# A change to a kernel

A Trainium2 kernel in Tile for eight cores. Each change is traced through the code before it is run; then its result is given, and at the end why.

## The inputs

From the reference program:

~~~python
kernel_name = 'mk_prb_d1_jaxref_r8_2837e1'
~~~

The reference program's inputs, by name, type and shape, before any split over the cores:

~~~text
L0_attn_hidden_states: bfloat16 [8, 512, 128]
L0_attn_Wq: bfloat16 [128, 128]
L0_attn_bq: bfloat16 [128]
L0_attn_Wk: bfloat16 [128, 128]
L0_attn_bk: bfloat16 [128]
L0_attn_Wv: bfloat16 [128, 128]
L0_attn_bv: bfloat16 [128]
L0_attn_Wo: bfloat16 [128, 128]
L0_attn_bo: bfloat16 [128]
L0_attn_Wpk: bfloat16 [128, 128]
L0_attn_bpk: bfloat16 [128]
L0_attn_Wpq: bfloat16 [128, 128]
L0_attn_bpq: bfloat16 [128]
L0_attn_rel_emb: bfloat16 [64, 128]
L0_attn_ln_g: bfloat16 [128]
L0_attn_ln_b: bfloat16 [128]
L0_ffn_router_w: bfloat16 [8, 128]
L0_ffn_w1_w: bfloat16 [8, 512, 128]
L0_ffn_w1_b: bfloat16 [8, 512]
L0_ffn_w2_w: bfloat16 [8, 128, 512]
L0_ffn_w2_b: bfloat16 [8, 128]
L0_ffn_wg_w: bfloat16 [8, 512, 128]
L0_ffn_wg_b: bfloat16 [8, 512]
~~~

## The kernel

This version passes the check below.

~~~python
import ml_dtypes
import numpy as np
import concourse.bass as bass
from concourse import mybir
BF = mybir.dt.bfloat16
F32 = mybir.dt.float32
ACTF = mybir.ActivationFunctionType
ALU = mybir.AluOpType
AX = mybir.AxisListType
NH, HD, S, H = 16, 8, 512, 128
E, F = 8, 512
SCALE = float(1.0 / np.sqrt(np.float32(24.0)))
BUCKET_POS = [32, 33, 34, 35, 36, 37, 38, 39, 40, 41, 42, 43, 44, 45, 46, 47, 48, 49, 50, 50, 51, 51, 52, 52, 53, 53,
              54, 54, 55, 55, 55, 56, 56, 56, 57, 57, 57, 58, 58, 58, 59, 59, 59, 59, 60, 60, 60, 60, 61, 61, 61, 61,
              61, 62, 62, 62, 62, 62]
BUCKET_NEG = [32, 31, 30, 29, 28, 27, 26, 25, 24, 23, 22, 21, 20, 19, 18, 17, 16, 15, 14, 14, 13, 13, 12, 12, 11, 11,
              10, 10, 9, 9, 9, 8, 8, 8, 7, 7, 7, 6, 6, 6, 5, 5, 5, 5, 4, 4, 4, 4, 3, 3, 3, 3, 3, 2, 2, 2, 2, 2, 1, 1,
              1, 1, 1, 1]
def bucket(delta):
    if delta >= 0:
        return BUCKET_POS[delta] if delta < len(BUCKET_POS) else 63
    return BUCKET_NEG[-delta] if -delta < len(BUCKET_NEG) else 0
UZ = 383
UY = 191
WZ = 368
WY = 176
GROUPS = [(0, 0), (0, 1), (1, 0), (1, 1)]
def make_consts():
    p = np.arange(128)
    h, d = p % 16, p // 16
    parts = {}
    parts["ident"] = np.eye(128)
    oh1 = np.zeros((128, UZ))
    for u in range(UZ):
        oh1[bucket(191 - u), u] = 1
    oh2 = np.zeros((128, UY))
    for u in range(UY):
        oh2[bucket(u - 95), u] = 1
    parts["oh1"] = oh1
    parts["oh2"] = oh2
    perm = np.zeros((128, 128))
    for i in range(128):
        perm[(i % 16) * 8 + i // 16, i] = 1
    parts["perm"] = perm
    n1 = 256 + UZ + UY
    for t in range(2):
        sb_, ra, rb = [], [], []
        for rot in range(2):
            sel = np.zeros((128, 128))
            r8 = np.zeros((128, 128))
            m63 = np.zeros((128, 128))
            m0 = np.zeros((128, 128))
            for i in range(128):
                if h[i] // 8 == t:
                    base = ((h[i] % 8) * 16 + 32 * rot) % 128
                    sel[i, base + d[i]] = 1
                    r8[i, base + 8] = 1
                    m63[i, base + 9: base + 12] = 1
                    m0[i, base + 12: base + 15] = 1
            sb_.append(sel)
            ra.append((r8, m63))
            rb.append((r8, m0))
        parts["S%d" % t] = np.concatenate([sb_[0], sb_[0], sb_[1], sb_[1]], 1)
        parts["A%d" % t] = np.concatenate([0 * sb_[0], ra[0][1], ra[1][1], ra[1][0]], 1)
        parts["B%d" % t] = np.concatenate([rb[0][0], rb[0][1], rb[1][1]], 1)
    row = p % 16
    mm = np.zeros((128, 128))
    ind = np.zeros((128, 256))
    k = np.arange(128)
    x = np.arange(256) - 64
    for i in range(128):
        r = row[i]
        if r < 8:
            mm[i] = 1
        elif 9 <= r <= 11:
            s = r - 9
            mm[i] = (k // 32 == s)
            ind[i] = (x >= 32 * s + 96)
        elif 12 <= r <= 14:
            s = r - 11
            mm[i] = (k // 32 == s)
            ind[i] = (x < 32 * s - 64)
    parts["mmid"] = mm
    parts["ind"] = ind
    parts["dmask"] = (15 - p[:, None] // 8 == np.arange(16)[None, :]).astype(np.float64)
    off = {}
    cur = 0
    cols = []
    for n, a in parts.items():
        off[n] = (cur, a.shape[1])
        cur += a.shape[1]
        cols.append(a)
    cb = np.concatenate(cols, 1).astype(ml_dtypes.bfloat16)
    cf = np.zeros((128, 3), np.float32)
    for par in range(2):
        cf[:, par] = ((p // 16) % 2 == par)
    cf[:, 2] = (row == 8)
    return cb, off, cf, n1
def make_buckets():
    q = np.arange(512).reshape(4, 128).T[:, :, None]
    d = q - np.arange(512)[None, None, :]
    tab = np.array([bucket(x) for x in range(-511, 512)])
    a = np.concatenate([tab[d + 511].reshape(128, 2048), np.tile(np.arange(64), (128, 1))], 1)
    return a.astype(ml_dtypes.bfloat16)
Z_MIN, Z_MAX = 1e-20, 1e33
def input_shard_spec():
    return {"L0_attn_hidden_states": (("core_a", "core_b", "hbm"), None, None)}
def ppos(c, q):
    if c == 0:
        return q + 64
    if c == 1:
        return q if q < 64 else (q + 704 if q < 320 else q + 256)
    if c == 2:
        return q + 1792 if q < 192 else (q + 1344 if q < 448 else q + 2048)
    return q + 1984
PIECES = [(0, 0, 512), (1, 0, 64), (1, 64, 320), (1, 320, 512), (2, 0, 192), (2, 192, 448), (2, 448, 512),
          (3, 0, 512)]
def kernel(tc, ins, outs):
    nc = tc.nc
    cbn, off, cfn, n1 = make_consts()
    cb_d = nc.inline_tensor(cbn, name="const_bf")
    cf_d = nc.inline_tensor(cfn, name="const_f32")
    ix_d = nc.inline_tensor(make_buckets(), name="const_buckets")
    g = {k.replace("L0_", ""): v for k, v in ins.items()}
    out = outs[0]
    with tc.sbuf_pool(name="sb", bufs=1) as sb, \
            tc.sbuf_pool(name="wk", bufs=3) as wk, \
            tc.sbuf_pool(name="pp", bufs=10) as pp, \
            tc.sbuf_pool(name="w2p", bufs=2) as w2p, \
            tc.sbuf_pool(name="wp", bufs=6) as wp, \
            tc.sbuf_pool(name="yp", bufs=2) as yp, \
            tc.sbuf_pool(name="zp", bufs=10) as zp, \
            tc.psum_pool(name="pu", bufs=4) as pu, \
            tc.tile_pool(name="dr", bufs=1, space=bass.MemoryType.DRAM) as dr, \
            tc.manual_schedule():
        def T(shape, dt, name):
            return sb.tile(shape, dt, name=name, tag=name)
        def unit():
            return pu.tile([128, 2, 512], F32, name="unit", tag="unit")
        def bank(dt=F32, n=512):
            return pu.tile([128, 2 * n], dt, name="unit", tag="unit")[:, 0:n]
        rel = T([64, 128], BF, "rel")
        xt = T([128, 4, 128], BF, "xt")
        cb = T([128, cbn.shape[1]], BF, "cb")
        cf = T([128, 3], F32, "cf")
        lng = T([64, 128], BF, "lng")
        lnb = T([64, 128], BF, "lnb")
        W = {n: T([128, 128], BF, n) for n in ["Wq", "Wk", "Wpk", "Wpq", "Wv", "Wo"]}
        cols = T([128, 4], BF, "cols")
        rows = T([1, 3, 128], BF, "rows")
        rwn = T([8, 128], BF, "rwn")
        b2 = T([8, 128], BF, "b2")
        bn_ = T([32, 2, 128], BF, "bn")
        nc.sync.dma_start(out=xt[:], in_=g["attn_hidden_states"][0].rearrange("(p c) d -> p c d", p=128))
        nc.scalar.dma_start(out=rel[:], in_=g["attn_rel_emb"][:, :])
        nc.sync.dma_start(out=cb[:, 0:n1], in_=cb_d[:, 0:n1])
        nc.scalar.dma_start(out=W["Wk"][:], in_=g["attn_Wk"][:, :])
        nc.gpsimd.dma_start(out=rwn[:], in_=g["ffn_router_w"][:, :])
        nc.gpsimd.dma_start(out=bn_[:, 0, :], in_=g["ffn_wg_b"].rearrange("e (c p) -> (e c) p", p=128))
        nc.gpsimd.dma_start(out=bn_[:, 1, :], in_=g["ffn_w1_b"].rearrange("e (c p) -> (e c) p", p=128))
        nc.scalar.dma_start(out=W["Wq"][:], in_=g["attn_Wq"][:, :])
        nc.scalar.dma_start(out=lng[:], in_=g["attn_ln_g"][None, :].to_broadcast([64, 128]))
        nc.scalar.dma_start(out=lnb[:], in_=g["attn_ln_b"][None, :].to_broadcast([64, 128]))
        nc.scalar.dma_start(out=W["Wpk"][:], in_=g["attn_Wpk"][:, :])
        nc.scalar.dma_start(out=W["Wpq"][:], in_=g["attn_Wpq"][:, :])
        ones = T([1, 512], BF, "ones")
        nc.vector.memset(ones[:], 1.0)
        onesq = T([128, 128], BF, "onesq")
        nc.vector.memset(onesq[:], 1.0)
        epsc = T([128, 8], F32, "epsc")
        nc.vector.memset(epsc[:], -0.5)
        warm = T([1, 1], F32, "warm")
        nc.scalar.activation(warm[:], epsc[0:1, 0:1], ACTF.Gelu)
        wT = {}
        def load_expert(e):
            for n in ("wg", "w1"):
                wT[n, e] = wp.tile([128, 1, 512], BF, name=n, tag=n)
                nc.sync.dma_start_transpose(wT[n, e][:], g["ffn_%s_w" % n][e])
            wT["w2", e] = wp.tile([128, 4, 128], BF, name="w2", tag="w2")
            nc.sync.dma_start_transpose(wT["w2", e][:], g["ffn_w2_w"][e])
        def C(n, rows_=128):
            o, w = off[n]
            return cb[0:rows_, o:o + w]
        rst = T([64, 6], F32, "rst")
        rmv = T([64, 2], F32, "rmv")
        st = T([128, 4, 6], F32, "st")
        mv = T([128, 4, 2], F32, "mv")
        rve = T([64, 1], F32, "rve")
        ve = T([128, 4], F32, "ve")
        rrs = T([64, 1], F32, "rrs")
        rs = T([128, 4], F32, "rs")
        for c in range(4):
            nc.vector.bn_stats(st[:, c, :], xt[:, c, :])
        for c in range(4):
            nc.vector.bn_aggr(mv[:, c, :], st[:, c, :])
        nc.vector.tensor_scalar(ve[:], mv[:, :, 1], 1e-5, None, op0=ALU.add)
        nc.gpsimd.tensor_tensor(out=rs[:], in0=ve[:], in1=epsc[:, 0:4], op=ALU.pow)
        nc.vector.bn_stats(rst[:], rel[:])
        nc.vector.bn_aggr(rmv[:], rst[:])
        nc.vector.tensor_scalar(rve[:], rmv[:, 1:2], 1e-5, None, op0=ALU.add)
        nc.gpsimd.tensor_tensor(out=rrs[:], in0=rve[:], in1=epsc[0:64, 0:1], op=ALU.pow)
        nc.gpsimd.dma_start(out=cols[:, 0:1], in_=g["attn_bq"][:, None])
        nc.gpsimd.dma_start(out=cols[:, 1:2], in_=g["attn_bk"][:, None])
        nc.gpsimd.dma_start(out=rows[:, 0, :], in_=g["attn_bpk"][None, :])
        nc.gpsimd.dma_start(out=rows[:, 1, :], in_=g["attn_bpq"][None, :])
        V1 = T([128, 4, 16, 32], BF, "V1")
        NBK = 4
        BKs = [T([128, 32 * 32 + 16], BF, "BK%d" % i) for i in range(NBK)]
        load_expert(0)
        nc.sync.dma_start(out=cb[:, n1:], in_=cb_d[:, n1:])
        load_expert(1)
        load_expert(2)
        nc.sync.dma_start(out=b2[:], in_=g["ffn_w2_b"][:, :])
        nc.sync.dma_start(out=cf[:], in_=cf_d[:, :])
        nc.sync.dma_start(out=W["Wv"][:], in_=g["attn_Wv"][:, :])
        nc.sync.dma_start(out=W["Wo"][:], in_=g["attn_Wo"][:, :])
        nc.sync.dma_start(out=cols[:, 2:3], in_=g["attn_bv"][:, None])
        nc.sync.dma_start(out=rows[:, 2, :], in_=g["attn_bo"][None, :])
        Wp = {}
        for n in ("Wk", "Wq"):
            Wp[n] = T([128, 128], BF, n + "p")
            nc.scalar.copy(Wp[n][:].rearrange("c (d h) -> c h d", d=8), W[n][:].rearrange("c (h d) -> c h d", d=8))
        xn = T([128, 4, 128], BF, "xn")
        for c in range(4):
            nc.vector.tensor_scalar(xn[:, c, :], xt[:, c, :], mv[:, c, 0:1], rs[:, c:c + 1],
                                    op0=ALU.subtract, op1=ALU.mult)
        pT2 = bank(BF, 1024)
        for c in range(4):
            nc.tensor.transpose(pT2[:, 128 * c:128 * c + 128], xt[:, c, :], C("ident"))
        nc.tensor.transpose(pT2[:, 512:520], rwn[:], C("ident", 8)[:, 0:8])
        nc.tensor.transpose(pT2[:, 520:552], bn_[:, 0, :], C("ident", 32)[:, 0:32])
        nc.tensor.transpose(pT2[:, 552:584], bn_[:, 1, :], C("ident", 32)[:, 0:32])
        pT = bank(BF, 1024)
        for c in range(4):
            nc.tensor.transpose(pT[:, 128 * c:128 * c + 128], xn[:, c, :], C("ident"))
        xnT = T([128, 512], BF, "xnT")
        xnN = T([128, 512], BF, "xnN")
        xnP = xnN[:].rearrange("p (a r) -> p r a", r=16)
        nc.vector.tensor_copy(xnT[:], pT[:, 0:512])
        xTr = T([128, 584], BF, "xTr")
        nc.scalar.copy(xTr[:], pT2[:, 0:584])
        nc.vector.tensor_copy(xnN[:].rearrange("q (p c) -> q p c", c=4),
                              pT[:, 0:512].rearrange("q (c p) -> q p c", c=4))
        re0 = T([64, 128], F32, "re0")
        nc.vector.tensor_scalar(re0[:], rel[:], rmv[:, 0:1], rrs[:, 0:1], op0=ALU.subtract, op1=ALU.mult)
        nc.vector.tensor_tensor(out=re0[:], in0=re0[:], in1=lng[:], op=ALU.mult)
        reb = T([64, 128], BF, "reb")
        nc.vector.tensor_tensor(out=reb[:], in0=re0[:], in1=lnb[:], op=ALU.add)
        rwT = xTr[:, 512:520]
        bgf = T([128, 64], F32, "bgf")
        nc.vector.tensor_copy(bgf[:], xTr[:, 520:584])
        lgt = T([128, 4, 8], F32, "lgt")
        mx = T([128, 4, 8], F32, "mx")
        ex = T([128, 4, 8], F32, "ex")
        gt = T([128, 4, 8], F32, "gt")
        gtb = T([128, 4, 8], BF, "gtb")
        pl = bank()
        for c in range(4):
            nc.tensor.matmul(pl[:, 8 * c:8 * c + 8], lhsT=xTr[:, 128 * c:128 * c + 128], rhs=rwT, start=True, stop=True)
        nc.tensor.matmul(pl[:, 32:40], lhsT=onesq[:], rhs=rwT, start=True, stop=True)
        lg = T([128, 5, 8], F32, "lg")
        nc.vector.tensor_copy(lg[:], pl[:, 0:40].rearrange("p (c e) -> p c e", c=5))
        mrs = T([128, 4], F32, "mrs")
        nc.vector.tensor_tensor(out=mrs[:], in0=mv[:, :, 0], in1=rs[:], op=ALU.mult)
        lg2 = T([128, 2, 4, 8], F32, "lg2")
        nc.vector.tensor_tensor(out=lg2[:, 0], in0=lg[:, 0:4, :], in1=rs[:, :, None].to_broadcast([128, 4, 8]),
                                op=ALU.mult)
        nc.vector.tensor_tensor(out=lg2[:, 1], in0=lg[:, 4:5, :].to_broadcast([128, 4, 8]),
                                in1=mrs[:, :, None].to_broadcast([128, 4, 8]), op=ALU.mult)
        nc.vector.tensor_tensor(out=lgt[:], in0=lg2[:, 0], in1=lg2[:, 1], op=ALU.subtract)
        for c in range(4):
            nc.vector.max(mx[:, c, :], lgt[:, c, :])
        nc.vector.tensor_tensor(out=ex[:], in0=lgt[:], in1=mx[:, :, 0:1].to_broadcast([128, 4, 8]), op=ALU.subtract)
        nc.scalar.activation(ex[:], ex[:], ACTF.Tanh, scale=0.5)
        nc.gpsimd.memset(V1[:], 1.0)
        for b in BKs:
            nc.gpsimd.memset(b[:], 0.0)
        def gates():
            sm = T([128, 4], F32, "sm")
            den = T([128, 4, 8], F32, "den")
            nc.vector.tensor_scalar(den[:], ex[:], -1.0, 1.0, op0=ALU.mult, op1=ALU.add)
            nc.vector.reciprocal(den[:], den[:])
            nc.vector.scalar_tensor_tensor(out=ex[:], in0=ex[:], scalar=1.0, in1=den[:], op0=ALU.add, op1=ALU.mult)
            nc.vector.reduce_sum(sm[:], ex[:], axis=AX.X)
            nc.vector.reciprocal(sm[:], sm[:])
            mk = T([128, 4, 8], F32, "mk")
            nc.vector.tensor_tensor(out=mk[:], in0=lgt[:], in1=mx[:, :, 1:2].to_broadcast([128, 4, 8]), op=ALU.is_ge)
            nc.vector.tensor_tensor(out=gt[:], in0=ex[:], in1=mk[:], op=ALU.mult)
            nc.vector.tensor_tensor(out=gt[:], in0=gt[:], in1=sm[:, :, None].to_broadcast([128, 4, 8]), op=ALU.mult)
            nc.vector.tensor_copy(gtb[:], gt[:])
        pE = T([128, UZ + UY], BF, "pE")
        pkE = pE[:, 0:UZ]
        pqE = pE[:, UZ:UZ + UY]
        p_d = dr.tile([128, UZ + UY], BF, name="p_d", tag="p_d")
        pcol = T([128, 2], F32, "pcol")
        reT = T([128, 64], BF, "reT")
        pos = T([64, 256], BF, "pos")
        def pos1():
            pr = bank(BF, 1024)
            nc.tensor.transpose(pr[:, 0:64], reb[:], C("ident", 64)[:, 0:64])
            yield
            nc.scalar.copy(reT[:], pr[:, 0:64])
        def pos2():
            ppo = bank()
            for i, n in enumerate(["Wpk", "Wpq"]):
                o = ppo[0:64, 128 * i:128 * i + 128]
                nc.tensor.matmul(o, lhsT=reT[:], rhs=W[n][:], start=True, stop=False)
                nc.tensor.matmul(o, lhsT=ones[:, 0:64], rhs=rows[:, i, :], start=False, stop=True)
            yield
            nc.scalar.copy(pos[:].rearrange("p (i d h) -> p i h d", i=2, d=8),
                           ppo[0:64, 0:256].rearrange("p (i h d) -> p i h d", i=2, d=8))
        def pos3():
            pe = unit()
            nc.tensor.matmul(pe[:, 0, 0:UZ], lhsT=pos[:, 0:128], rhs=C("oh1", 64), start=True, stop=True)
            nc.tensor.matmul(pe[:, 1, 0:UY], lhsT=pos[:, 128:256], rhs=C("oh2", 64), start=True, stop=True)
            yield
            nc.scalar.copy(pkE, pe[:, 0, 0:UZ])
            nc.scalar.copy(pqE, pe[:, 1, 0:UY])
            nc.sync.dma_start(out=p_d[:, :], in_=pE[:])
            nc.vector.tensor_copy(pcol[:, 0:1], pqE[:, UY - 1:UY])
            nc.vector.tensor_copy(pcol[:, 1:2], pqE[:, 0:1])
        colf = T([128, 4], F32, "colf")
        kp = T([128, 512], BF, "kp")
        qp = T([128, 512], BF, "qp")
        q_d = dr.tile([16, 128, 32], BF, name="q_d", tag="q_d")
        k_d = dr.tile([16, 128, 32], BF, name="k_d", tag="k_d")
        BQc = T([128, 16, 32], BF, "BQc")
        BKc = T([128, 16, 32], BF, "BKc")
        def kq1():
            pcl = bank()
            nc.tensor.matmul(pcl[:, 0:2], lhsT=C("perm"), rhs=cols[:, 0:2], start=True, stop=True)
            pqk = unit()
            nc.tensor.matmul(pqk[:, 1, :], lhsT=Wp["Wk"][:], rhs=xnP, start=True, stop=True)
            nc.tensor.matmul(pqk[:, 0, :], lhsT=Wp["Wq"][:], rhs=xnP, start=True, stop=True)
            yield
            nc.scalar.copy(colf[:, 0:2], pcl[:, 0:2])
            nc.scalar.activation(kp[:], pqk[:, 1, :], ACTF.Identity, bias=colf[:, 1:2])
            nc.scalar.activation(qp[:], pqk[:, 0, :], ACTF.Identity, bias=colf[:, 0:1])
            for d, a in ((k_d, kp), (q_d, qp)):
                nc.sync.dma_start(out=bass.AP(d[:, :, :].tensor, 15 * 4096, [[32, 128], [-4096, 16], [1, 32]]),
                                  in_=a[:].rearrange("p (r a) -> p r a", r=16))
        def fetch_qk():
            for dst, d in ((BKc, k_d), (BQc, q_d)):
                nc.sync.dma_start(out=dst[:].rearrange("p h a -> p (h a)"),
                                  in_=d[:, :, :].rearrange("r (d h) a -> (r d) (h a)", d=8))
        Z, ZZ = {}, {}
        def fetch(gi, j, eng):
            t, par = GROUPS[gi]
            h = 8 * t + par + 2 * j
            z = zp.tile([128, UZ + WY], BF, name="Z", tag="Z")
            eng.dma_start(out=z[:], in_=bass.AP(p_d[:, :].tensor, h * (UZ + UY),
                                                [[1, 16], [16 * (UZ + UY), 8], [1, UZ + WY]]))
            Z[gi, j] = z
            ZZ[gi, j] = z[:, UZ:UZ + WY]
        QB, QM, KA = {}, {}, {}
        qn = qp[:].rearrange("p (r a) -> p a r", r=16)
        kn = kp[:].rearrange("p (r a) -> p a r", r=16)
        KB, EX, EV = {}, {}, {}
        def drain(t, o, i, b):
            if t == 0:
                nc.scalar.activation(o, i, ACTF.Identity, bias=b)
            else:
                nc.vector.tensor_scalar(o, i, b, None, op0=ALU.add)
        def prepA(t):
            pc = bank()
            for rot in range(2):
                s = C("S%d" % t)[:, 256 * rot:256 * rot + 128]
                nc.tensor.matmul(pc[:, 2 * rot:2 * rot + 1], lhsT=s, rhs=pkE[:, 0:1], start=True, stop=True)
                nc.tensor.matmul(pc[:, 2 * rot + 1:2 * rot + 2], lhsT=s, rhs=pkE[:, UZ - 1:UZ], start=True, stop=True)
            yield
            KB[t] = T([128, 4], F32, "kb%d" % t)
            nc.vector.tensor_copy(KB[t][:], pc[:, 0:4])
        def prepX(t):
            e_ = T([128, 512], BF, "ex%d" % t)
            nc.vector.scalar_tensor_tensor(out=e_[:], in0=C("A%d" % t), scalar=pcol[:, 0:1], in1=C("S%d" % t),
                                           op0=ALU.mult, op1=ALU.add)
            nc.vector.scalar_tensor_tensor(out=e_[:, 0:384], in0=C("B%d" % t), scalar=pcol[:, 1:2],
                                           in1=e_[:, 0:384], op0=ALU.mult, op1=ALU.add)
            for i, v in enumerate(("up", "mid0", "mid1", "low")):
                EX[t, v] = e_[:, 128 * i:128 * i + 128]
        def prepB(t):
            ku = unit()
            nc.tensor.matmul(ku[:, 0, :], lhsT=C("S%d" % t)[:, 0:128], rhs=qn, start=True, stop=True)
            nc.tensor.matmul(ku[:, 1, :], lhsT=C("S%d" % t)[:, 384:512], rhs=qn, start=True, stop=True)
            yield
            for rot in range(2):
                qb = T([128, 640], BF, "QB%d%d" % (t, rot))
                nc.gpsimd.memset(qb[:, 0:64], 0.0)
                nc.gpsimd.memset(qb[:, 576:640], 0.0)
                drain(t, qb[:, 64:576], ku[:, rot, :], cf[:, 2:3])
                QB[t, rot] = qb
                qm = T([128, 2, 256], BF, "QM%d%d" % (t, rot))
                win = qb[:, 256 * rot:256 * rot + 256]
                win = bass.AP(win.tensor, win.offset, [list(win.ap[0]), [128, 2], [1, 256]])
                nc.gpsimd.tensor_tensor(out=qm[:], in0=win, in1=C("ind")[:, None, :].to_broadcast([128, 2, 256]),
                                        op=ALU.add)
                QM[t, rot] = qm
        def prepC(t):
            kl = unit()
            nc.tensor.matmul(kl[:, 0, :], lhsT=EX[t, "low"], rhs=kn, start=True, stop=True)
            nc.tensor.matmul(kl[:, 1, :], lhsT=EX[t, "up"], rhs=kn, start=True, stop=True)
            yield
            for i, v in enumerate(("low", "up")):
                EV[t, v] = T([128, 512], BF, "ka%s%d" % (v, t))
                b = KB[t][:, 2:3] if v == "low" else KB[t][:, 1:2]
                drain(t, EV[t, v][:], kl[:, i, :], b)
        def prepD(t):
            km = unit()
            nc.tensor.matmul(km[:, 0, :], lhsT=EX[t, "mid0"], rhs=kn, start=True, stop=True)
            nc.tensor.matmul(km[:, 1, :], lhsT=EX[t, "mid1"], rhs=kn, start=True, stop=True)
            yield
            for rot in range(2):
                e_ = T([128, 512], BF, "kam%d%d" % (t, rot))
                nc.vector.tensor_tensor(out=e_[:].rearrange("p (c k) -> p c k", c=4),
                                        in0=km[:, rot, :].rearrange("p (c k) -> p c k", c=4),
                                        in1=C("mmid")[:, None, :].to_broadcast([128, 4, 128]), op=ALU.mult)
                EV[t, "mid%d" % rot] = e_
        def prepE(t, par, vs=("low", "up", "mid0", "mid1")):
            for v in vs:
                kk = T([128, 512], BF, "KA%s%d%d" % (v, t, par))
                nc.gpsimd.tensor_scalar(kk[:], EV[t, v][:], cf[:, par:par + 1], 1.0, op0=ALU.mult, op1=ALU.mult)
                KA[v, t, par] = kk
        def values():
            pv_ = bank()
            for c in range(4):
                nc.tensor.matmul(pv_[:, 128 * c:128 * c + 128], lhsT=xnN[:, 128 * c:128 * c + 128],
                                 rhs=W["Wv"][:], start=True, stop=True)
            yield
            nc.vector.tensor_copy(V1[:, :, :, 0:8], pv_[:].rearrange("p (c h d) -> p c h d", c=4, h=16))
        def far_base(gi, j, un):
            t, par = GROUPS[gi]
            def mm(o, c, v, rot, q0, q1, start):
                b = (32 * j + 32 * rot) % 128
                nc.tensor.matmul(o, lhsT=KA[v, t, par][b:b + 32, 128 * c:128 * c + 128],
                                 rhs=QB[t, rot][b:b + 32, 64 + q0:64 + q1], start=start, stop=True,
                                 skip_group_check=True, tile_position=(b, 0))
            return [lambda: mm(un[:, 0, 0:320], 0, "low", 1, 192, 512, True),
                    lambda: mm(un[:, 1, 192:512], 3, "up", 0, 0, 320, True),
                    lambda: mm(un[:, 0, 320:512], 1, "low", 1, 320, 512, False),
                    lambda: mm(un[:, 1, 0:192], 2, "up", 0, 0, 192, False)]
        def expand(gi, j, n):
            hh = 8 * GROUPS[gi][0] + GROUPS[gi][1] + 2 * j
            BQ = wk.tile([128, 16, 32], BF, name="BQ", tag="BQ")
            nc.vector.tensor_tensor(out=BQ[:], in0=BQc[:, hh, None, :].to_broadcast([128, 16, 32]),
                                    in1=C("dmask")[:, :, None].to_broadcast([128, 16, 32]), op=ALU.mult)
            BK = BKs[n % NBK]
            nc.gpsimd.tensor_tensor(out=BK[:, 0:1024].rearrange("p (a x) -> p a x", a=32)[:, :, 16:32],
                                    in0=BKc[:, hh, :, None].to_broadcast([128, 32, 16]),
                                    in1=C("dmask")[:, None, :].to_broadcast([128, 32, 16]), op=ALU.mult)
            return BQ, BK
        def mid_base(gi, j, un):
            t, par = GROUPS[gi]
            g0 = 32 * j
            g1 = (32 * j + 32) % 128
            def mm(o, c, v, rot, rhs, start):
                b = g1 if rot else g0
                nc.tensor.matmul(o, lhsT=KA[v, t, par][b:b + 32, 128 * c:128 * c + 128], rhs=rhs, start=start,
                                 stop=False, skip_group_check=True, tile_position=(b, 0))
            qa = QM[t, 0][g0:g0 + 32]
            qb = QM[t, 1][g1:g1 + 32]
            ba = QB[t, 0][g0:g0 + 32]
            bb = QB[t, 1][g1:g1 + 32]
            return [lambda: mm(un[:, 0, 0:64], 1, "up", 0, ba[:, 64:128], True),
                    lambda: mm(un[:, 1, 448:512], 2, "low", 1, bb[:, 64 + 448:64 + 512], True),
                    lambda: mm(un[:, 0, 64:256], 0, "mid0", 0, qa[:, 0, 64:256], False),
                    lambda: mm(un[:, 1, 0:256], 2, "mid1", 1, qb[:, 0, :], False),
                    lambda: mm(un[:, 0, 256:512], 1, "mid0", 0, qa[:, 1, :], False),
                    lambda: mm(un[:, 1, 256:448], 3, "mid1", 1, qb[:, 1, 0:192], False)]
        def mid_c2p(gi, j, BQ, un):
            for o in range(-64, 192, 16):
                for b in range(2):
                    c0 = 1 if o < 0 and b == 0 else 2 * b
                    c1 = 3 if o >= 128 and b == 1 else 2 * b + 2
                    ov = un[:, b, :].rearrange("p (c x) -> p c x", c=2)[:, c0 - 2 * b:c1 - 2 * b, o + 64:o + 80]
                    a0 = 8 * c0 + o // 16
                    n = c1 - c0
                    rhs = BQ[:, :, a0:a0 + 8 * (n - 1) + 1:8].rearrange("p r c -> p c r")
                    nc.tensor.matmul(ov, lhsT=Z[gi, j][:, 176 - o:176 - o + 128], rhs=rhs, start=False, stop=False,
                                     skip_group_check=True)
        def mid_p2c(gi, j, BK, un):
            for c in range(4):
                for i in range(2):
                    for s in range(4):
                        lo, hi = 32 * s - 64, 32 * s + 96
                        lo = max(lo, 0) if c == 0 else lo
                        hi = min(hi, 128) if c == 3 else hi
                        a = 32 * (8 * c + 2 * s + i) + (16 if i == 0 else 0)
                        col = 256 * (c % 2) + lo + 64
                        y = lo - 32 * s - 16 * i + 80
                        nc.tensor.matmul(un[32 * s:32 * s + 32, c // 2, col:col + hi - lo], lhsT=BK[:, a:a + 32],
                                         rhs=ZZ[gi, j][:, y:y + hi - lo], start=False, stop=(i == 1),
                                         skip_group_check=True, tile_position=(0, 32 * s))
        def head_step(gi, j, ops_, Ps):
            j2 = (j + 2) % 4
            uf, um = unit(), unit()
            of, om = far_base(gi, j2, uf), mid_base(gi, j, um)
            for i in range(6):
                if i < 4:
                    of[i]()
                om[i]()
            yield
            p = Ps[j2][:]
            nc.scalar.activation(bass.AP(p.tensor, p.offset + 256, [list(p.ap[0]), [1536, 2], [1, 512]]), uf[:],
                                 ACTF.Exp, scale=SCALE)
            yield
            BQ, BK = ops_
            mid_c2p(gi, j, BQ, um)
            mid_p2c(gi, j, BK, um)
            p = Ps[j][:]
            nc.scalar.activation(bass.AP(p.tensor, p.offset, [list(p.ap[0]), [768, 4], [1, 256]]),
                                 um[:].rearrange("p b (c x) -> p (b c) x", c=2), ACTF.Exp, scale=SCALE)
        czs = {}
        def pv(gi, Pd):
            t, par = GROUPS[gi]
            pvb = bank()
            for c, q0, q1 in PIECES:
                for j in range(4):
                    h = 8 * t + par + 2 * j
                    a = ppos(c, q0)
                    nc.tensor.matmul(pvb[32 * j:32 * j + 32, q0:q1], lhsT=V1[:, c, h, :],
                                     rhs=Pd[j][:, a:a + q1 - q0], start=(c == 0), stop=(c == 3),
                                     skip_group_check=True, tile_position=(0, 32 * j))
            czs[gi] = T([128, 512], BF, "cz%d" % gi)
            nc.vector.tensor_copy(czs[gi][:], pvb)
        rall = T([128, 4, 4, 4], F32, "rall")
        ctxN = T([128, 4, 2, 4, 2, 8], BF, "ctxN")
        def norm(gi):
            t, par = GROUPS[gi]
            pt = bank(BF, 1024)
            for c in range(4):
                nc.tensor.transpose(pt[:, 128 * c:128 * c + 128], czs[gi][:].rearrange("p (x c) -> p c x", c=4)[:, c],
                                    C("ident"))
            v = pt[:, 0:512].rearrange("p (c j r) -> p c j r", c=4, j=4)
            nc.vector.reciprocal(rall[:, gi], v[:, :, :, 8])
            nc.vector.tensor_tensor(out=ctxN[:, :, t, :, par, :], in0=v[:, :, :, 0:8],
                                    in1=rall[:, gi, :, :, None].to_broadcast([128, 4, 4, 8]), op=ALU.mult)
        def zcheck():
            ok = T([128, 2, 64], F32, "ok")
            cnt = T([128, 1], F32, "cnt")
            cntb = T([128, 1], BF, "cntb")
            r = rall[:].rearrange("p g c j -> p (g c j)")
            nc.vector.tensor_scalar(ok[:, 0], r, 1.0 / Z_MAX, None, op0=ALU.is_ge)
            nc.vector.scalar_tensor_tensor(out=ok[:, 1], in0=r, scalar=1.0 / Z_MIN, in1=ok[:, 0],
                                           op0=ALU.is_le, op1=ALU.mult)
            nc.vector.reduce_sum(cnt[:], ok[:, 1], axis=AX.X)
            nc.vector.tensor_copy(cntb[:], cnt[:])
            yield
            pc = bank()
            nc.tensor.matmul(pc[0:1, 0:1], lhsT=cntb[:], rhs=onesq[:, 0:1], start=True, stop=True)
            nc.vector.tensor_scalar(flag[:], pc[0:1, 0:1], 8191.5, None, op0=ALU.is_lt)
        flag = T([1, 1], mybir.dt.int32, "flag")
        def exact_attention(dst, src):
            def big(dt=BF):
                return pp.tile([128, 2560 if dt == BF else 1280], dt, name="P", tag="P")
            ix = big()
            nc.sync.dma_start(out=ix[:, 0:2112], in_=ix_d[:, :])
            idx = ix[:, 0:2048].rearrange("p (c k) -> p c k", c=4)
            Sc = [big(F32)[:, 0:1024].rearrange("p (c k) -> p c k", c=2) for _ in range(2)]
            tm = [big(F32)[:, 0:1024].rearrange("p (c k) -> p c k", c=2) for _ in range(2)]
            mask_ = big()
            mask = mask_[:, 0:2048].rearrange("p (c k) -> p c k", c=4)
            ramp = mask_[:, 2048:2176].bitcast(F32)
            nc.vector.tensor_copy(ramp, ix[:, 2048:2112])
            Pe = big()[:, 0:2048].rearrange("p (c k) -> p c k", c=4)
            PT = big()[:, 0:2048].rearrange("p (c q) -> p c q", c=4)
            sm = big()
            qh, kh, pkT, pqT = sm[0:8, 0:512], sm[0:8, 512:1024], sm[0:8, 1024:1088], sm[0:8, 1088:1152]
            ctx = sm[:, 1152:1664].rearrange("p (c d) -> p c d", c=4)
            ctxTf = sm[:, 1664:2176]
            fl = sm[:, 2176:2560].bitcast(F32)
            c2 = big(F32)[:, 0:256].rearrange("p (c b) -> p c b", c=4)
            mxr, nb, rzr = fl[:, 0:4], fl[:, 4:8], fl[:, 8:12]
            with tc.For_i(0, NH, 1) as h:
                u = unit()
                sel = C("ident")[:, bass.ds(h, 8, 16)]
                nc.tensor.matmul(u[0:8, 0, :], lhsT=sel, rhs=qn, start=True, stop=True)
                nc.tensor.matmul(u[0:8, 1, :], lhsT=sel, rhs=kn, start=True, stop=True)
                nc.vector.tensor_copy(sm[0:8, 0:1024], u[0:8].rearrange("p b n -> p (b n)"))
                u = bank()
                for i in range(2):
                    nc.tensor.matmul(u[0:8, 64 * i:64 * i + 64], lhsT=pos[:, bass.ds(h + 128 * i, 8, 16)],
                                     rhs=C("ident", 64)[:, 0:64], start=True, stop=True)
                nc.vector.tensor_copy(sm[0:8, 1024:1152], u[0:8, 0:128])
                u = bank()
                for c in range(4):
                    nc.tensor.matmul(u[:, 64 * c:64 * c + 64], lhsT=qh[:, 128 * c:128 * c + 128], rhs=pkT,
                                     start=True, stop=True)
                nc.vector.tensor_copy(c2, u[:, 0:256].rearrange("p (c b) -> p c b", c=4))
                for i in range(2):
                    nc.vector.memset(Sc[i], 0.0)
                with tc.For_i(0, 64, 1) as b:
                    u = bank()
                    nc.tensor.matmul(u, lhsT=pqT[:, bass.ds(b, 1)].to_broadcast([8, 128]), rhs=kh,
                                     start=True, stop=True)
                    nc.vector.tensor_scalar(mask, idx, ramp[:, bass.ds(b, 1)], None, op0=ALU.is_equal)
                    for c in range(4):
                        nc.vector.scalar_tensor_tensor(out=tm[c // 2][:, c % 2], in0=u, scalar=c2[:, c, bass.ds(b, 1)],
                                                       in1=mask[:, c], op0=ALU.add, op1=ALU.mult)
                    for i in range(2):
                        nc.vector.tensor_tensor(out=Sc[i], in0=Sc[i], in1=tm[i], op=ALU.add)
                for i in range(2):
                    u = unit()
                    for cc_ in range(2):
                        nc.tensor.matmul(u[:, cc_, :], lhsT=qh[:, 128 * (2 * i + cc_):128 * (2 * i + cc_) + 128],
                                         rhs=kh, start=True, stop=True)
                    nc.vector.tensor_tensor(out=Sc[i], in0=Sc[i], in1=u[:], op=ALU.add)
                    nc.vector.reduce_max(mxr[:, 2 * i:2 * i + 2], Sc[i], axis=AX.X)
                nc.vector.tensor_scalar(nb, mxr, -SCALE, None, op0=ALU.mult)
                for c in range(4):
                    nc.scalar.activation(Pe[:, c], Sc[c // 2][:, c % 2], ACTF.Exp, scale=SCALE, bias=nb[:, c:c + 1])
                for kc in range(4):
                    u = bank(BF, 1024)
                    for c in range(4):
                        nc.tensor.transpose(u[:, 128 * c:128 * c + 128], Pe[:, c, 128 * kc:128 * kc + 128], C("ident"))
                    nc.vector.tensor_copy(PT[:, kc], u[:, 0:512])
                u = bank()
                for c in range(4):
                    for kc in range(4):
                        vh = V1[:, kc].rearrange("p h d -> p (h d)")[:, bass.ds(h * 32, 16)]
                        nc.tensor.matmul(u[:, 16 * c:16 * c + 16], lhsT=PT[:, kc, 128 * c:128 * c + 128], rhs=vh,
                                         start=(kc == 0), stop=(kc == 3), skip_group_check=True)
                uv = u[:, 0:64].rearrange("p (c d) -> p c d", c=4)
                nc.vector.reciprocal(rzr, uv[:, :, 8])
                nc.vector.tensor_tensor(out=ctx[:, :, bass.ds(h * 8, 8)], in0=uv[:, :, 0:8],
                                        in1=rzr[:, :, None].to_broadcast([128, 4, 8]), op=ALU.mult)
            u = bank(BF, 1024)
            for c in range(4):
                nc.tensor.transpose(u[:, 128 * c:128 * c + 128], ctx[:, c], C("ident"))
            nc.vector.tensor_copy(ctxTf, u[:, 0:512])
            u = bank()
            for c in range(4):
                o = u[:, 128 * c:128 * c + 128]
                nc.tensor.matmul(o, lhsT=ones[:, 0:128], rhs=brow[:], start=True, stop=False, skip_group_check=True)
                nc.tensor.matmul(o, lhsT=ctxTf.rearrange("p (x c) -> p c x", c=4)[:, c], rhs=W["Wo"][:],
                                 start=False, stop=True, skip_group_check=True)
            nc.vector.tensor_tensor(out=dst[:], in0=u.rearrange("p (c d) -> p c d", c=4), in1=src[:], op=ALU.add)
        acc = T([128, 4, 128], F32, "acc")
        att = T([128, 4, 128], F32, "att")
        ON_POOL = ()
        ON_ACT = (2,)
        def ffn_in(e, fc, hT):
            u = unit()
            nc.tensor.matmul(u[:, 0, :], lhsT=wT["wg", e][:, 0, 128 * fc:128 * fc + 128], rhs=xnT[:],
                             start=True, stop=True)
            nc.tensor.matmul(u[:, 1, :], lhsT=wT["w1", e][:, 0, 128 * fc:128 * fc + 128], rhs=xnT[:],
                             start=True, stop=True)
            yield
            y = wk.tile([128, 512], BF, name="y", tag="y")
            i = 4 * e + fc
            nc.scalar.activation(y[:], u[:, 0, :], ACTF.Gelu, bias=bgf[:, i:i + 1])
            if (e, fc) in ON_POOL:
                z = wk.tile([128, 512], BF, name="z", tag="z")
                nc.scalar.activation(z[:], u[:, 1, :], ACTF.Identity, bias=bgf[:, 32 + i:33 + i])
                nc.gpsimd.tensor_tensor(out=hT[:, fc, :], in0=z[:], in1=y[:], op=ALU.mult)
                return
            nc.vector.scalar_tensor_tensor(out=hT[:, fc, :], in0=u[:, 1, :], scalar=bgf[:, 32 + i:33 + i], in1=y[:],
                                           op0=ALU.add, op1=ALU.mult)
        def ffn_out(e, hT, last=None):
            u = bank()
            for c in range(4):
                for fc in range(4):
                    nc.tensor.matmul(u[:, 128 * c:128 * c + 128], lhsT=hT[:, fc, 128 * c:128 * c + 128],
                                     rhs=wT["w2", e][:, fc, :], start=(fc == 0), stop=(fc == 3),
                                     skip_group_check=True)
            yield
            if e in ON_ACT:
                ys = yp.tile([128, 4, 128], F32, name="ys", tag="ys")
                for c in range(4):
                    nc.scalar.activation(ys[:, c, :], u[:, 128 * c:128 * c + 128], ACTF.Copy, scale=gt[:, c, e:e + 1])
                nc.gpsimd.tensor_tensor(out=acc[:], in0=acc[:], in1=ys[:], op=ALU.add)
                return
            for c in range(4):
                nc.vector.scalar_tensor_tensor(out=last[c // 2][:, c % 2, :] if last else acc[:, c, :],
                                               in0=u[:, 128 * c:128 * c + 128], scalar=gt[:, c, e:e + 1],
                                               in1=(att if last else acc)[:, c, :], op0=ALU.mult, op1=ALU.add)
        def run(gen):
            for _ in gen:
                pass
        lag = []
        def step(gen):
            next(gen, None)
            if lag:
                run(lag.pop())
            lag.append(gen)
        def flush():
            while lag:
                run(lag.pop())
        def new_h():
            return w2p.tile([128, 4, 512], BF, name="hT", tag="hT")
        gT = T([8, 512], BF, "gT")
        def acc0a():
            pgt = bank(BF, 1024)
            for c in range(4):
                nc.tensor.transpose(pgt[0:8, 128 * c:128 * c + 128], gtb[:, c, :], C("ident"))
            yield
            nc.scalar.copy(gT[:], pgt[0:8, 0:512])
        def acc0b():
            pb2 = bank()
            for c in range(4):
                nc.tensor.matmul(pb2[:, 128 * c:128 * c + 128], lhsT=gT[:, 128 * c:128 * c + 128], rhs=b2[:],
                                 start=True, stop=True)
            yield
            nc.scalar.copy(acc[:], pb2.rearrange("p (c d) -> p c d", c=4))
            nc.gpsimd.tensor_tensor(out=acc[:], in0=acc[:], in1=xt[:], op=ALU.add)
        brow = T([1, 128], BF, "brow")
        ctxT = T([128, 512], BF, "ctxT")
        def outproj0():
            pb = bank()
            nc.tensor.matmul(pb[0:1, 0:128], lhsT=cols[:, 2:3], rhs=W["Wo"][:], start=True, stop=False)
            nc.tensor.matmul(pb[0:1, 0:128], lhsT=ones[:, 0:1], rhs=rows[:, 2, :], start=False, stop=True)
            yield
            nc.vector.tensor_copy(brow[:], pb[0:1, 0:128])
        def outproj1():
            pt = bank(BF, 1024)
            for c in range(4):
                nc.tensor.transpose(pt[:, 128 * c:128 * c + 128],
                                    ctxN[:, c].rearrange("p t j r d -> p (t j r d)"), C("ident"))
            yield
            nc.scalar.copy(ctxT[:], pt[:, 0:512])
        def outproj():
            po = bank()
            for c in range(4):
                o = po[:, 128 * c:128 * c + 128]
                nc.tensor.matmul(o, lhsT=ones[:, 0:128], rhs=brow[:], start=True, stop=False, skip_group_check=True)
                nc.tensor.matmul(o, lhsT=ctxT[:, 128 * c:128 * c + 128], rhs=W["Wo"][:], start=False, stop=True,
                                 skip_group_check=True)
            yield
            nc.vector.tensor_tensor(out=att[:], in0=po.rearrange("p (c d) -> p c d", c=4), in1=acc[:], op=ALU.add)
        def zfetch(gi):
            for j in range(4):
                fetch(gi, j, nc.sync)
        E_PRE = 6
        def plain(*fs):
            def gen():
                for f in fs:
                    f()
                return
                yield
            return gen
        side = {
            0: [pos1, kq1, plain(gates), pos2],
            1: [acc0a, acc0b, pos3, plain(lambda: prepX(0))],
            2: [lambda: prepA(0), None, lambda: prepB(0), lambda: prepC(0)],
            3: [None, lambda: prepD(0), None, None],
            4: [plain(lambda: prepE(0, 0)), None, None, None],
            5: [plain(lambda: expands(0)), None, None, None],
        }
        late = {0: [plain(lambda: prepE(0, 1, ("low", "up"))), values, plain(lambda: prepX(1))],
                1: [plain(lambda: prepE(0, 1, ("mid0", "mid1"))), lambda: prepA(1)],
                2: [lambda: prepB(1)],
                3: [lambda: prepC(1)],
                4: [lambda: prepD(1)],
                5: [plain(lambda: prepE(1, 0, ("low", "up")))],
                6: [plain(lambda: prepE(1, 0, ("mid0", "mid1")))],
                8: [plain(lambda: prepE(1, 1, ("low", "up"))), outproj0],
                9: [plain(lambda: prepE(1, 1, ("mid0", "mid1")))]}
        loads = {0: [lambda: load_expert(3), lambda: load_expert(4)],
                 1: [fetch_qk, lambda: load_expert(5), lambda: zfetch(0), lambda: zfetch(1)],
                 2: [], 3: [], 4: [], 5: []}
        heads = [(gi, j) for gi in range(4) for j in range(4)]
        exq, Pt = {}, {}
        def expands(n):
            exq[n] = expand(*heads[n], n)
        DEFER = 2
        held = []
        pend = None
        for e in range(E_PRE):
            hT = new_h()
            for fc in range(4):
                step(ffn_in(e, fc, hT))
                if fc == 2 and pend and e < E_PRE - DEFER + 1:
                    step(ffn_out(*pend))
                    pend = None
                f = side[e][fc]
                if f:
                    step(f())
            for f in loads[e]:
                f()
            if pend:
                held.append(pend)
            pend = (e, hT)
        load_expert(6)
        load_expert(7)
        Pt[0] = [pp.tile([128, 2560], BF, name="P", tag="P") for _ in range(4)]
        first = head_step(0, 0, exq[0], Pt[0])
        next(first)
        flush()
        next(first)
        held.append(pend)
        for i, hd in enumerate(held):
            late[i + 1].append(lambda hd=hd: ffn_out(*hd))
        for n, (gi, j) in enumerate(heads):
            if j == 0 and gi:
                Pt[gi] = [pp.tile([128, 2560], BF, name="P", tag="P") for _ in range(4)]
            if n + 1 < 16:
                expands(n + 1)
            run(head_step(gi, j, exq.pop(n), Pt[gi]) if n else first)
            for f in late.get(n, []):
                run(f())
            if gi >= 1 and j == 0:
                pv(gi - 1, Pt[gi - 1])
                if gi < 3:
                    zfetch(gi + 1)
            if gi >= 1 and j == 2:
                norm(gi - 1)
        mine = [T([128, 2, 128], BF, "mine%d" % i) for i in range(2)]
        every = [pp.tile([128, 2560], BF, name="P", tag="P")[:, 0:2048].rearrange("p (b f) -> p b f", b=8)
                 for i in range(2)]
        h6 = new_h()
        g0 = ffn_in(6, 0, h6)
        next(g0)
        pv(3, Pt[3])
        run(g0)
        step(ffn_in(6, 1, h6))
        step(ffn_in(6, 2, h6))
        norm(3)
        step(ffn_in(6, 3, h6))
        h7 = new_h()
        step(ffn_in(7, 0, h7))
        step(outproj1())
        step(ffn_in(7, 1, h7))
        zc = zcheck()
        next(zc)
        step(ffn_in(7, 2, h7))
        step(ffn_out(6, h6))
        run(zc)
        step(ffn_in(7, 3, h7))
        bad = nc.values_load(flag[0:1, 0:1], min_val=0, max_val=1)
        step(outproj())
        flush()
        with tc.If(bad > 0, preferred_fallthrough_block=False):
            exact_attention(att, acc)
        run(ffn_out(7, h7, last=mine))
        ov = out.rearrange("b (p c) d -> p b (c d)", p=128)
        with tc.collective(replica_groups=[list(range(8))], shared_outs=every, sems=2) as cc:
            for i in range(2):
                cc.remote_dma_broadcast_einops(every[i], mine[i][:].rearrange("p c d -> p (c d)"),
                                               remote_sem=cc.sems[i], repeat="R p f -> S p R f")
            for i in range(2):
                cc.wait_inc(cc.sems[i], 16, acquire=[every[i]])
        for i in range(2):
            (nc.sync if i == 0 else nc.scalar).dma_start(out=ov[:, :, 256 * i:256 * i + 256], in_=every[i])
~~~

## The check

Each version is built for the chip and then run in the instruction-level simulator with its race detector on. The run must end, and the outputs must be finite and agree with the reference within bounds. A version can fail by a data race, a semaphore race, a deadlock, NaN or inf, wrong values, a read of memory that it has not written, or a refusal by the build. The simulator fills memory that was never written with NaN and refuses most reads of bytes that still belong to an earlier tile. Tile gives a tile its slot at its first write; tiles of one tag take their slots in the order in which the code first writes them, while other ready work may be reordered; a deadlock over slots is found when the kernel is built.

## Change 1, to the kernel above

~~~diff
--- before.py
+++ after.py
@@ -539,10 +539,9 @@
             cnt = T([128, 1], F32, "cnt")
             cntb = T([128, 1], BF, "cntb")
             r = rall[:].rearrange("p g c j -> p (g c j)")
-            nc.vector.tensor_scalar(ok[:, 0], r, 1.0 / Z_MAX, None, op0=ALU.is_ge)
-            nc.vector.scalar_tensor_tensor(out=ok[:, 1], in0=r, scalar=1.0 / Z_MIN, in1=ok[:, 0],
-                                           op0=ALU.is_le, op1=ALU.mult)
-            nc.vector.reduce_sum(cnt[:], ok[:, 1], axis=AX.X)
+            nc.vector.tensor_scalar(ok[:, 0], r, 1.0 / Z_MAX, 1.0 / Z_MIN, op0=ALU.max, op1=ALU.min)
+            nc.vector.scalar_tensor_tensor(out=ok[:, 1], in0=ok[:, 0], scalar=1.0, in1=r, op0=ALU.mult,
+                                           op1=ALU.is_equal, accum_out=cnt[:])
             nc.vector.tensor_copy(cntb[:], cnt[:])
             yield
             pc = bank()
@@ -552,6 +551,12 @@
         def exact_attention(dst, src):
             def big(dt=BF):
                 return pp.tile([128, 2560 if dt == BF else 1280], dt, name="P", tag="P")
+            us = [unit() for _ in range(3)]
+            def fu():
+                us.append(us.pop(0))
+                return us[-1]
+            def fb():
+                return fu()[:, 0, :].bitcast(BF)
             ix = big()
             nc.sync.dma_start(out=ix[:, 0:2112], in_=ix_d[:, :])
             idx = ix[:, 0:2048].rearrange("p (c k) -> p c k", c=4)
@@ -571,17 +576,17 @@
             c2 = big(F32)[:, 0:256].rearrange("p (c b) -> p c b", c=4)
             mxr, nb, rzr = fl[:, 0:4], fl[:, 4:8], fl[:, 8:12]
             with tc.For_i(0, NH, 1) as h:
-                u = unit()
+                u = fu()
                 sel = C("ident")[:, bass.ds(h, 8, 16)]
                 nc.tensor.matmul(u[0:8, 0, :], lhsT=sel, rhs=qn, start=True, stop=True)
                 nc.tensor.matmul(u[0:8, 1, :], lhsT=sel, rhs=kn, start=True, stop=True)
                 nc.vector.tensor_copy(sm[0:8, 0:1024], u[0:8].rearrange("p b n -> p (b n)"))
-                u = bank()
+                u = fu()[:, 0, :]
                 for i in range(2):
                     nc.tensor.matmul(u[0:8, 64 * i:64 * i + 64], lhsT=pos[:, bass.ds(h + 128 * i, 8, 16)],
                                      rhs=C("ident", 64)[:, 0:64], start=True, stop=True)
                 nc.vector.tensor_copy(sm[0:8, 1024:1152], u[0:8, 0:128])
-                u = bank()
+                u = fu()[:, 0, :]
                 for c in range(4):
                     nc.tensor.matmul(u[:, 64 * c:64 * c + 64], lhsT=qh[:, 128 * c:128 * c + 128], rhs=pkT,
                                      start=True, stop=True)
@@ -589,7 +594,7 @@
                 for i in range(2):
                     nc.vector.memset(Sc[i], 0.0)
                 with tc.For_i(0, 64, 1) as b:
-                    u = bank()
+                    u = fu()[:, 0, :]
                     nc.tensor.matmul(u, lhsT=pqT[:, bass.ds(b, 1)].to_broadcast([8, 128]), rhs=kh,
                                      start=True, stop=True)
                     nc.vector.tensor_scalar(mask, idx, ramp[:, bass.ds(b, 1)], None, op0=ALU.is_equal)
@@ -599,7 +604,7 @@
                     for i in range(2):
                         nc.vector.tensor_tensor(out=Sc[i], in0=Sc[i], in1=tm[i], op=ALU.add)
                 for i in range(2):
-                    u = unit()
+                    u = fu()
                     for cc_ in range(2):
                         nc.tensor.matmul(u[:, cc_, :], lhsT=qh[:, 128 * (2 * i + cc_):128 * (2 * i + cc_) + 128],
                                          rhs=kh, start=True, stop=True)
@@ -609,11 +614,11 @@
                 for c in range(4):
                     nc.scalar.activation(Pe[:, c], Sc[c // 2][:, c % 2], ACTF.Exp, scale=SCALE, bias=nb[:, c:c + 1])
                 for kc in range(4):
-                    u = bank(BF, 1024)
+                    u = fb()
                     for c in range(4):
                         nc.tensor.transpose(u[:, 128 * c:128 * c + 128], Pe[:, c, 128 * kc:128 * kc + 128], C("ident"))
                     nc.vector.tensor_copy(PT[:, kc], u[:, 0:512])
-                u = bank()
+                u = fu()[:, 0, :]
                 for c in range(4):
                     for kc in range(4):
                         vh = V1[:, kc].rearrange("p h d -> p (h d)")[:, bass.ds(h * 32, 16)]
@@ -623,11 +628,11 @@
                 nc.vector.reciprocal(rzr, uv[:, :, 8])
                 nc.vector.tensor_tensor(out=ctx[:, :, bass.ds(h * 8, 8)], in0=uv[:, :, 0:8],
                                         in1=rzr[:, :, None].to_broadcast([128, 4, 8]), op=ALU.mult)
-            u = bank(BF, 1024)
+            u = fb()
             for c in range(4):
                 nc.tensor.transpose(u[:, 128 * c:128 * c + 128], ctx[:, c], C("ident"))
             nc.vector.tensor_copy(ctxTf, u[:, 0:512])
-            u = bank()
+            u = fu()[:, 0, :]
             for c in range(4):
                 o = u[:, 128 * c:128 * c + 128]
                 nc.tensor.matmul(o, lhsT=ones[:, 0:128], rhs=brow[:], start=True, stop=False, skip_group_check=True)
@@ -822,15 +827,19 @@
         zc = zcheck()
         next(zc)
         step(ffn_in(7, 2, h7))
+        step(ffn_in(7, 3, h7))
         step(ffn_out(6, h6))
         run(zc)
-        step(ffn_in(7, 3, h7))
+        go = outproj()
+        next(go)
         bad = nc.values_load(flag[0:1, 0:1], min_val=0, max_val=1)
-        step(outproj())
         flush()
+        out7 = ffn_out(7, h7, last=mine)
+        next(out7)
+        run(go)
         with tc.If(bad > 0, preferred_fallthrough_block=False):
             exact_attention(att, acc)
-        run(ffn_out(7, h7, last=mine))
+        run(out7)
         ov = out.rearrange("b (p c) d -> p b (c d)", p=128)
         with tc.collective(replica_groups=[list(range(8))], shared_outs=every, sems=2) as cc:
             for i in range(2):
~~~

### Trace

1. The hunks, in order.
 - `zcheck`: two compares and a `reduce_sum` become a clamp into `ok[:, 0]` and an equality into `ok[:, 1]` with `accum_out=cnt[:]`.
 - `exact_attention`: three tiles of tag "unit" are made once as `us`; `fu()` rotates them, and `fb()` gives bank 0 of one as BF.
 - Loop bodies and tail: every `unit()`/`bank()` becomes `fu()`, `fu()[:, 0, :]` or `fb()`.
 - Tail of the kernel: `ffn_in(7, 3)` moves ahead of `ffn_out(6)`. `outproj` is opened before `values_load` and closed after the matmuls of `ffn_out(7)`. The latter's bank stays live across the `If`.

2. Arithmetic of `zcheck`. `r` is `rall` as [128, 64] fp32; all four `norm` calls precede `next(zc)` in the code. The new line gives min(max(r, 1e-33), 1e20); both bounds are normal fp32 numbers. For r inside the bounds the value is r bit for bit, times 1.0 is r, and equality gives 1. Sixty-four ones per partition make 8192 over the `onesq` matmul, above 8191.5, so `flag` is 0. For r = 0 (Z infinite) the clamp gives 1e-33, which is unequal. For r infinite it gives 1e20, unequal. For NaN, whichever value the clamp gives, equality with NaN is false. The old predicate is kept, and 64 is exact in BF for `cntb`.

3. Does `accum_out` write `cnt` before `nc.vector.tensor_copy(cntb[:], cnt[:])`? It is an operand of the traced instruction, fp32 [128, 1], so Tile records a write of it. The Trainium skill's page on scalar operands and state across instructions says that the accumulator read rejects int32; `cnt` is F32. The skill does not say which operator this instruction's accumulator folds with. If it sums, `flag` is right. A fold that undercounts would set `flag` to 1 and take the exact branch, which computes the same attention. A low count therefore costs time rather than values. Both `ok` halves and `r` start at partition 0, so no quadrant differs.

4. Rotation of `us`. `us.append(us.pop(0))` moves the head to the tail and returns it: calls give 0, 1, 2, 0, and so on. The body of `h` is traced once. Its calls are: qk unit 0, pos bank 1, c2 bank 2, inner `b` loop 0, two score units 1 and 2, four transposes 0, 1, 2, 0, and PV 1. That makes 11 calls. After the loop, `fb()` takes 2 and the last bank is 0. First writes come in the order 0, 1, 2, which is the order of creation.

5. Is a tile overwritten before its reader is done? In the body, tile 0 is written by `sel` matmuls, read into `sm`, and next written in the `b` loop. Tile 1 goes from pos to scores, with `tensor_copy(sm[0:8, 1024:1152], ...)` between. Each reuse is a WAR on one tile, and Tile tracks it from access history. On a middle trip, h = 7, the body starts with tile 0 after PV left tile 1. The default back edge drains all engines. The `b` loop has one tile for 64 trips, with the same barrier at its edge. This costs overlap only.

6. Can a tile made outside the `For_i`, first written inside and used after it be handled? `sm` already has that life: made before the loop, first written by `tensor_copy(sm[0:8, 0:1024], ...)` within it, then read after it through `ctx`. `us` has the same shape of life, so its accesses follow a traced path. Reads cover written parts only: `u[0:8]` after matmuls to partitions 0-7, `u[:, 0:256]` after four 64-column writes, `u[:, 0:512]` BF after four transposes.

7. Types and bits. `fu()[:, 0, :]` is [128, 512] F32, one bank of 2048 bytes; bitcast to BF gives 1024 elements, and the transposes use 512 with unit step. Transpose runs of 128 elements start on 4-byte boundaries. Later fp32 groups in such a bank open with `start=True`. The PSUM page of the Trainium skill says that `first_mm` clears the whole bank on the quadrants written and that the first write overwrites, so bits left by an earlier use do not leak in. In PV, group c finishes kc = 3 before c + 1 starts, so clearing bits then harms no open sum.

8. Slots of tag "unit": four slots, two banks each. The tail by hand: `step(ffn_in(7, 3))` opens u73 and closes u72. `step(ffn_out(6, h6))` opens u6 and closes u73. `run(zc)` opens and finishes `pc`, with u6 live: two. `next(go)` opens po: u6 and po. `flush()` finishes u6. `next(out7)` opens u7: po and u7. `run(go)` finishes po. In the `If`: u7 plus the three `us`, which is exactly four. Is a fifth ever opened before u7 is read? Every allocation in `exact_attention` now goes through `fu`, so none is. A ring order would agree: after u7 the next three slots are the other ones. No slot cycle arises.

9. Data order in the tail. `ffn_out(6)` reads `h6`; `ffn_in(6, 3)` was closed when `ffn_in(7, 0)` stepped. `out7` reads `h7`; `ffn_in(7, 3)` was closed by `step(ffn_out(6, h6))`. `outproj` needs `ctxT`, closed by `step(ffn_in(7, 1, h7))`, and `brow` from `outproj0` at head 8. Is `acc` complete when `att` is formed? `flush()` runs expert 6's four updates of `acc` before `run(go)` reads it. `exact_attention(att, acc)` then has the same `acc`, and `run(out7)` adds onto `att` after the `If`. The sum is unchanged.

10. Could `values_load` stall a needed instruction? `flag` depends on the `pc` matmul and a VectorE compare, both ahead of it in the code; the po matmuls are ahead as well. `out7`'s matmuls come after and are needed by nothing that `flag` waits for. No cycle forms.

11. u7 across the branch: TensorE writes it before, VectorE reads it after. Inside, TensorE writes and VectorE reads other slots, so other banks. That cross-engine dependency over the `If` resembles the earlier one in which TensorE read `h7`, written by VectorE before the branch. Tile places the wait, whichever way the branch goes.

12. Weighing. The riskiest new access is u7 held over the `If` with three more units inside; `us = [unit() for _ in range(3)]` closes it, since 1 + 3 = 4 slots. The residual doubt is the `accum_out` form and the builder's view of a unit first written within a nested loop. No printed line breaks either. The forecast is a pass.

Verdict before the run: it passes the check (chance of passing: 86 in 100).

### Result

The version passed the check.

## Why change 1 passed

A near version deadlocked:

~~~text
concourse.bass_interp.DeadlockException: Deadlock detected!
Tile unit_2450 (needed by I-2425, BassTileConditionalBlock from kernel.py::834) is waiting for a slot of tag 'unit' (without tag= or offset=, a tile's tag is its name) of pool 'pu' (bufs=4); only 1 of that tag's slots is held (by unit_2407), but this control-flow block can't start until as many are free as its body uses.
If the tiles on a line above must be live at the same time, raise bufs= for their tag or give some of them another tag.
Core 0, ins I-2561, InstTensorScalarPtr from kernel.py::672 deadlocked waiting for instruction I-2560, InstTensorTensor from kernel.py::635 to complete in instruction I-2561
[cut]
~~~

From that version to this one:

~~~diff
--- before.py
+++ after.py
@@ -552,4 +552,10 @@
             def big(dt=BF):
                 return pp.tile([128, 2560 if dt == BF else 1280], dt, name="P", tag="P")
+            us = [unit() for _ in range(3)]
+            def fu():
+                us.append(us.pop(0))
+                return us[-1]
+            def fb():
+                return fu()[:, 0, :].bitcast(BF)
             ix = big()
             nc.sync.dma_start(out=ix[:, 0:2112], in_=ix_d[:, :])
@@ -571,15 +577,15 @@
             mxr, nb, rzr = fl[:, 0:4], fl[:, 4:8], fl[:, 8:12]
             with tc.For_i(0, NH, 1) as h:
-                u = unit()
+                u = fu()
                 sel = C("ident")[:, bass.ds(h, 8, 16)]
                 nc.tensor.matmul(u[0:8, 0, :], lhsT=sel, rhs=qn, start=True, stop=True)
                 nc.tensor.matmul(u[0:8, 1, :], lhsT=sel, rhs=kn, start=True, stop=True)
                 nc.vector.tensor_copy(sm[0:8, 0:1024], u[0:8].rearrange("p b n -> p (b n)"))
-                u = bank()
+                u = fu()[:, 0, :]
                 for i in range(2):
                     nc.tensor.matmul(u[0:8, 64 * i:64 * i + 64], lhsT=pos[:, bass.ds(h + 128 * i, 8, 16)],
                                      rhs=C("ident", 64)[:, 0:64], start=True, stop=True)
                 nc.vector.tensor_copy(sm[0:8, 1024:1152], u[0:8, 0:128])
-                u = bank()
+                u = fu()[:, 0, :]
                 for c in range(4):
                     nc.tensor.matmul(u[:, 64 * c:64 * c + 64], lhsT=qh[:, 128 * c:128 * c + 128], rhs=pkT,
@@ -589,5 +595,5 @@
                     nc.vector.memset(Sc[i], 0.0)
                 with tc.For_i(0, 64, 1) as b:
-                    u = bank()
+                    u = fu()[:, 0, :]
                     nc.tensor.matmul(u, lhsT=pqT[:, bass.ds(b, 1)].to_broadcast([8, 128]), rhs=kh,
                                      start=True, stop=True)
@@ -599,5 +605,5 @@
                         nc.vector.tensor_tensor(out=Sc[i], in0=Sc[i], in1=tm[i], op=ALU.add)
                 for i in range(2):
-                    u = unit()
+                    u = fu()
                     for cc_ in range(2):
                         nc.tensor.matmul(u[:, cc_, :], lhsT=qh[:, 128 * (2 * i + cc_):128 * (2 * i + cc_) + 128],
@@ -609,9 +615,9 @@
                     nc.scalar.activation(Pe[:, c], Sc[c // 2][:, c % 2], ACTF.Exp, scale=SCALE, bias=nb[:, c:c + 1])
                 for kc in range(4):
-                    u = bank(BF, 1024)
+                    u = fb()
                     for c in range(4):
                         nc.tensor.transpose(u[:, 128 * c:128 * c + 128], Pe[:, c, 128 * kc:128 * kc + 128], C("ident"))
                     nc.vector.tensor_copy(PT[:, kc], u[:, 0:512])
-                u = bank()
+                u = fu()[:, 0, :]
                 for c in range(4):
                     for kc in range(4):
@@ -623,9 +629,9 @@
                 nc.vector.tensor_tensor(out=ctx[:, :, bass.ds(h * 8, 8)], in0=uv[:, :, 0:8],
                                         in1=rzr[:, :, None].to_broadcast([128, 4, 8]), op=ALU.mult)
-            u = bank(BF, 1024)
+            u = fb()
             for c in range(4):
                 nc.tensor.transpose(u[:, 128 * c:128 * c + 128], ctx[:, c], C("ident"))
             nc.vector.tensor_copy(ctxTf, u[:, 0:512])
-            u = bank()
+            u = fu()[:, 0, :]
             for c in range(4):
                 o = u[:, 128 * c:128 * c + 128]
~~~

The place most at risk is the PSUM tile opened by `next(out7)`. `run(out7)` reads it only after the `If`, because its `scalar_tensor_tensor` takes `att`, which the arm may rewrite. One of the four "unit" slots is therefore held while the block waits to start.

`us = [unit() for _ in range(3)]` keeps this right. Every PSUM request in `exact_attention` now rotates over those three tiles through `fu()` or `fb()`, so 1 + 3 = 4 = `bufs=4`.

The near version made a new tile at each of the arm's 13 calls of `unit()` or `bank()`, with the Python loops unrolled: 11 in the body of `h` and 2 after it. Its message gives the deciding rule: a control-flow block "can't start until as many are free as its body uses". It reports one slot held, by unit_2407, so three were free and the body must have needed four.

The other half of the cycle is I-2561 waiting for I-2560. These are likely the gated addition of `ffn_out(7)` and the final `tensor_tensor` into `dst` inside the arm. The block waits for a slot whose reader waits for the block.

In the kernel before the change, `step(outproj())` and `flush()` closed the open units, and `ffn_out(7)` began after the `If`, so no unit was held across it.

The trace in hindsight. The forecast was right. Step 8 decided it: u7 plus three `us` makes four, with no fifth tile opened. The near version's deadlock confirms that this limit is real, though the rule that a block needs its slots free before it starts comes from the message and was not in the trace.

Recounted: 11 `fu` calls in the body of `h`, 2 after it, tile 2 and then tile 0 last; 64 × 128 = 8192. 

The pass settles that the builder accepts the `accum_out` form and units made before `For_i` but first written inside it. It does not show which arm ran or how the accumulator folds, so step 3's doubt about the fold stays open. A chip run is not run.

To carry over. When a PSUM tile is left open across a Tile `If` and its reader depends on what the arm writes, add the slots held outside to those the arm's body uses, and check that the sum fits `bufs` of that tag.
